# A change to a kernel

A Trainium2 kernel in Tile for eight cores. Each change is traced through the code before it is run; then its result is given, and at the end why.

## The reference

~~~python
import numpy as np
import jax
import jax.numpy as jnp
def _softmax(x, axis=-1):
    return jax.nn.softmax(x, axis=axis)
def _gelu(x):
    return jax.nn.gelu(x, approximate=True)
def _silu(x):
    return jax.nn.silu(x)
def _sigmoid(x):
    return jax.nn.sigmoid(x)
def _layernorm(x, axis=-1, eps=1e-05):
    m = jnp.mean(x, axis=axis, keepdims=True)
    v = jnp.var(x, axis=axis, keepdims=True)
    return (x - m) / jnp.sqrt(v + eps)
def _scatter_add(tgt, idx, src, axis=0):
    return tgt.at[idx].add(src)
def _segment_sum(src, seg, n):
    return jax.ops.segment_sum(src, seg, n)
kernel_name = 'mk_macaron_d1_jaxref_r2_50e679'
def setup_float32(seed: int=0):
    np.random.seed(seed)
    _w = jnp.asarray
    def _L0_attn_setup():
        import jax, jax.numpy as jnp
        import numpy as np
        DIM = 512
        HEADS = 16
        HEAD_DIM = DIM // HEADS
        K = 13
        NS = K // 2
        SCALE = HEAD_DIM ** (-0.5)
        key = jax.random.key(0)
        ks = jax.random.split(key, 5)
        B, L = (2, 2048)
        x = jax.random.normal(ks[0], (B, L, DIM), jnp.float32)
        qkv_w = jax.random.normal(ks[1], (3 * DIM, DIM), jnp.float32) * 0.02
        qkv_b = jnp.zeros((3 * DIM,), jnp.float32)
        rpb = jax.random.normal(ks[2], (HEADS, 2 * K - 1), jnp.float32) * 0.02
        proj_w = jax.random.normal(ks[3], (DIM, DIM), jnp.float32) * 0.02
        proj_b = jnp.zeros((DIM,), jnp.float32)
        return dict(x=x, qkv_w=qkv_w, qkv_b=qkv_b, rpb=rpb, proj_w=proj_w, proj_b=proj_b)
    _L0_attn_in = _L0_attn_setup()
    def _L0_ffn_setup():
        import jax, jax.numpy as jnp
        import numpy as np
        BLOCK_SIZE = 32
        FP6_E2M3_MAX = 7.5
        def _build_fp6_e2m3_grid():
            vals = set()
            for bits in range(64):
                s = bits >> 5 & 1
                e = bits >> 3 & 3
                m = bits & 7
                v = m / 8.0 if e == 0 else (1.0 + m / 8.0) * 2.0 ** (e - 1)
                vals.add(-v if s else v)
            return np.array(sorted(vals), dtype=np.float32)
        _GRID = jnp.asarray(_build_fp6_e2m3_grid())
        def _nearest_on_grid(x, grid):
            idx = jnp.clip(jnp.searchsorted(grid, x), 0, grid.shape[0] - 1)
            idx_lo = jnp.maximum(idx - 1, 0)
            v_hi = grid[idx]
            v_lo = grid[idx_lo]
            return jnp.where(jnp.abs(x - v_lo) <= jnp.abs(x - v_hi), v_lo, v_hi)
        def _mx_quantize(t, eps=1e-30):
            rows, K = t.shape
            blocks = t.reshape(rows, K // BLOCK_SIZE, BLOCK_SIZE)
            scales = jnp.maximum(jnp.max(jnp.abs(blocks), axis=-1) / FP6_E2M3_MAX, eps)
            q = _nearest_on_grid(blocks / scales[..., None], _GRID)
            return (q, scales)
        key = jax.random.key(0)
        k1, k2, k3 = jax.random.split(key, 3)
        x = jax.random.normal(k1, (8, 4096, 512), dtype=jnp.float32)
        weight = jax.random.normal(k2, (512, 512), dtype=jnp.float32) * 0.02
        bias = jax.random.normal(k3, (512,), dtype=jnp.float32) * 0.02
        return {'x': x, 'weight': weight, 'bias': bias}
    _L0_ffn_in = _L0_ffn_setup()
    _d = {'L0_attn_x': _L0_attn_in['x'], 'L0_attn_qkv_w': _L0_attn_in['qkv_w'], 'L0_attn_qkv_b': _L0_attn_in['qkv_b'], 'L0_attn_rpb': _L0_attn_in['rpb'], 'L0_attn_proj_w': _L0_attn_in['proj_w'], 'L0_attn_proj_b': _L0_attn_in['proj_b'], 'L0_ffn_weight': _L0_ffn_in['weight'], 'L0_ffn_bias': _L0_ffn_in['bias']}
    _x0 = _d['L0_attn_x']
    _d['L0_attn_x'] = jax.random.normal(jax.random.fold_in(jax.random.key(0), 1), (4, 4096, 512), dtype=_x0.dtype)
    del _x0
    return _d
def reference_float32(L0_attn_x, L0_attn_qkv_w, L0_attn_qkv_b, L0_attn_rpb, L0_attn_proj_w, L0_attn_proj_b, L0_ffn_weight, L0_ffn_bias):
    def _L0_attn_ref(x, qkv_w, qkv_b, rpb, proj_w, proj_b):
        import jax, jax.numpy as jnp
        import numpy as np
        DIM = 512
        HEADS = 16
        HEAD_DIM = DIM // HEADS
        K = 13
        NS = K // 2
        SCALE = HEAD_DIM ** (-0.5)
        B, L, C = x.shape
        qkv = (x @ qkv_w.T + qkv_b).reshape(B, L, 3, HEADS, HEAD_DIM).transpose(2, 0, 3, 1, 4)
        q, k, v = (qkv[0] * SCALE, qkv[1], qkv[2])
        i = jnp.arange(L)
        ni = jnp.clip(i - NS, 0, L - K)
        pi = NS + jnp.where(i < NS, NS - i, 0) + jnp.where(i + NS >= L, L - i - 1 - NS, 0)
        j = jnp.arange(K)
        nbr = ni[:, None] + j[None, :]
        bidx = pi[:, None] + j[None, :]
        kg = k[:, :, nbr, :]
        vg = v[:, :, nbr, :]
        attn = jnp.einsum('bhld,bhlkd->bhlk', q, kg) + rpb[:, bidx][None]
        attn = jax.nn.softmax(attn, axis=-1)
        out = jnp.einsum('bhlk,bhlkd->bhld', attn, vg)
        out = out.transpose(0, 2, 1, 3).reshape(B, L, C)
        return out @ proj_w.T + proj_b
    def _L0_ffn_ref(x, weight, bias):
        import jax, jax.numpy as jnp
        import numpy as np
        BLOCK_SIZE = 32
        FP6_E2M3_MAX = 7.5
        def _build_fp6_e2m3_grid():
            vals = set()
            for bits in range(64):
                s = bits >> 5 & 1
                e = bits >> 3 & 3
                m = bits & 7
                v = m / 8.0 if e == 0 else (1.0 + m / 8.0) * 2.0 ** (e - 1)
                vals.add(-v if s else v)
            return np.array(sorted(vals), dtype=np.float32)
        _GRID = jnp.asarray(_build_fp6_e2m3_grid())
        def _nearest_on_grid(x, grid):
            idx = jnp.clip(jnp.searchsorted(grid, x), 0, grid.shape[0] - 1)
            idx_lo = jnp.maximum(idx - 1, 0)
            v_hi = grid[idx]
            v_lo = grid[idx_lo]
            return jnp.where(jnp.abs(x - v_lo) <= jnp.abs(x - v_hi), v_lo, v_hi)
        def _mx_quantize(t, eps=1e-30):
            rows, K = t.shape
            blocks = t.reshape(rows, K // BLOCK_SIZE, BLOCK_SIZE)
            scales = jnp.maximum(jnp.max(jnp.abs(blocks), axis=-1) / FP6_E2M3_MAX, eps)
            q = _nearest_on_grid(blocks / scales[..., None], _GRID)
            return (q, scales)
        batch_shape = x.shape[:-1]
        in_features = x.shape[-1]
        x2 = x.astype(jnp.float32).reshape(-1, in_features)
        w2 = weight.astype(jnp.float32)
        xq, xs = _mx_quantize(x2)
        wq, ws = _mx_quantize(w2)
        xd = (xq * xs[..., None]).reshape(x2.shape)
        wd = (wq * ws[..., None]).reshape(w2.shape)
        out = xd @ wd.T + bias
        return out.reshape(*batch_shape, -1)
    x = L0_attn_x
    x = x + 0.5 * _L0_ffn_ref(_layernorm(x, axis=-1), L0_ffn_weight, L0_ffn_bias)
    x = x + _L0_attn_ref(_layernorm(x, axis=-1), L0_attn_qkv_w, L0_attn_qkv_b, L0_attn_rpb, L0_attn_proj_w, L0_attn_proj_b)
    x = x + 0.5 * _L0_ffn_ref(_layernorm(x, axis=-1), L0_ffn_weight, L0_ffn_bias)
    return x
_drawn_inputs = setup_float32
def setup_float32(seed=0):
    import zlib
    import numpy as np
    out = dict(_drawn_inputs(seed))
    spreads = {'L0_attn_qkv_b': (0.0, 0.1), 'L0_attn_proj_b': (0.0, 0.1)}
    factors = {'L0_attn_rpb': 48.072, 'L0_ffn_bias': 3.017}
    for name, (base, spread) in spreads.items():
        noise = np.random.default_rng([zlib.crc32(name.encode()), seed]).standard_normal(out[name].shape)
        drawn = base * np.exp(spread * noise) if base else spread * noise
        out[name] = jnp.asarray(drawn.astype(out[name].dtype))
    for name, factor in factors.items():
        out[name] = (out[name] * factor).astype(out[name].dtype)
    return out
def setup_inputs():
    return {k: jnp.asarray(v).astype(jnp.bfloat16) for k, v in setup_float32(0).items()}
def reference(**inputs):
    out = reference_float32(**{k: v.astype(jnp.float32) for k, v in inputs.items()})
    return jax.tree.map(lambda v: v.astype(jnp.bfloat16), out)
~~~

## The kernel

This version passes the check below.

~~~python
import concourse.bass as bass
from concourse import mybir
from concourse.libnrt import PhysicalAddress, get_dma_mask_from_physical, logical_to_physical_core_id
from concourse.masks import make_identity
A = mybir.AluOpType
F32 = mybir.dt.float32
BF = mybir.dt.bfloat16
I16 = mybir.dt.int16
ET = mybir.EngineType
ACT = mybir.ActivationFunctionType
AX = mybir.AxisListType.X
NTOK = 16384
OWN = 2048
HALO = 6
LOC = OWN + 2 * HALO
QH = 52
QP = 2 * QH
NB = 10
KPAD = 2092
QPAD = NB * 2 * QP
SCALE = 32 ** -0.5
EPS = 1e-5
def input_shard_spec():
    return {}
def kernel(tc, ins, outs):
    nc = tc.nc
    xin = ins["L0_attn_x"].rearrange("b l d -> (b l) d")
    wqkv, bqkv = ins["L0_attn_qkv_w"], ins["L0_attn_qkv_b"]
    rpb, wp, bp = ins["L0_attn_rpb"], ins["L0_attn_proj_w"], ins["L0_attn_proj_b"]
    wf, bf = ins["L0_ffn_weight"], ins["L0_ffn_bias"]
    out = outs[0].rearrange("b l d -> (b l) d")
    pid = nc.partition_id()
    import contextlib
    with contextlib.ExitStack() as es:
        ec = es.enter_context
        const = ec(tc.sbuf_pool(name="const", bufs=1))
        big = ec(tc.sbuf_pool(name="big", bufs=1))
        wk = ec(tc.sbuf_pool(name="wk", bufs=2))
        wa = ec(tc.sbuf_pool(name="wa", bufs=3))
        w4 = ec(tc.sbuf_pool(name="w4", bufs=4))
        sm = ec(tc.sbuf_pool(name="sm", bufs=6))
        cp = ec(tc.sbuf_pool(name="cp", bufs=4))
        xld = ec(tc.sbuf_pool(name="xld", bufs=5))
        pmm = ec(tc.psum_pool(name="pmm", bufs=2))
        ptr = ec(tc.psum_pool(name="ptr", bufs=2))
        psS = ec(tc.psum_pool(name="psS", bufs=2))
        pso = ec(tc.psum_pool(name="pso", bufs=2))
        def perm_view(ap):
            return ap.rearrange("p (b j) -> p j b", b=16)
        def jb(ap):
            return ap.rearrange("p (j b) -> p j b", b=16)
        ec(tc.manual_schedule(engines={ET.Pool}))
        gath = nc.dram_tensor("gath", [8, 8, 128, 1024], BF)
        xnT = big.tile([128, 4, KPAD], BF, name="xnT")
        QT = big.tile([128, 4, QPAD], BF, name="QT")
        KT = big.tile([128, 4, KPAD], BF, name="KT")
        aT = QT
        x1 = big.tile([128, 16, 512], BF, name="x1")
        x1h = big.tile([128, 512], BF, name="x1h")
        nc.gpsimd.memset(xnT[:, :, LOC:KPAD], 0.0)
        nc.gpsimd.memset(QT[:, :, OWN:QPAD], 0.0)
        nc.gpsimd.memset(KT[:, :, LOC:KPAD], 0.0)
        wfn = QT[:, :, 512:1024]
        for rt in range(4):
            nc.sync.dma_start(out=wfn[:, rt, :], in_=wf[:, :].rearrange("(b j) i -> j b i", j=32)[8 * rt:8 * rt + 8])
        xcur = {}
        def load_x(g):
            t = xld.tile([128, 2, 512], BF, name="xs")
            nc.sync.dma_start(out=t[:], in_=xin[bass.ds(pid * OWN + 256 * g, 256), :].rearrange("(p t) d -> p t d", t=2))
            xcur[g] = t
        load_x(0)
        xh = big.tile([12, 512], BF, name="xh")
        nc.sync.dma_start(out=xh[0:6, :], in_=xin[bass.ds((pid + 7) % 8 * OWN + (OWN - 6), 6), :])
        nc.sync.dma_start(out=xh[6:12, :], in_=xin[bass.ds((pid + 1) % 8 * OWN, 6), :])
        load_x(1)
        load_x(2)
        wqn = {}
        def load_wq(c):
            wqn[c] = KT[:, :, 512 * c:512 * c + 512]
            nc.scalar.dma_start(out=wqn[c], in_=wqkv[512 * c:512 * c + 512, :].rearrange("(t p) d -> p t d", p=128))
        load_wq(0)
        bq = const.tile([128, 12], BF, name="bq")
        nc.scalar.dma_start(out=bq[:], in_=bqkv[:].rearrange("(t p) -> p t", p=128))
        brq = const.tile([1, 512], BF, name="brq")
        nc.scalar.dma_start(out=brq[:], in_=bqkv[0:512].unsqueeze(0))
        rp = const.tile([16, 25], BF, name="rp")
        nc.scalar.dma_start(out=rp[:], in_=rpb[:, :])
        brow = const.tile([128, 2, 512], BF, name="brow")
        nc.scalar.dma_start(out=brow[:, 0, :], in_=bf[:].unsqueeze(0).broadcast_to([128, 512]))
        nc.scalar.dma_start(out=brow[:, 1, :], in_=bp[:].unsqueeze(0).broadcast_to([128, 512]))
        load_wq(1)
        load_wq(2)
        wpn = QT[:, :, 0:512]
        for rt in range(4):
            nc.sync.dma_start(out=wpn[:, rt, :], in_=wp[:, :].rearrange("(b j) i -> j b i", j=32)[8 * rt:8 * rt + 8])
        ident = const.tile([128, 128], BF, name="ident")
        make_identity(nc, ident[:])
        mhalf = const.tile([128, 1], F32, name="mhalf")
        nc.vector.memset(mhalf[:], -0.5)
        bqf = const.tile([128, 12], F32, name="bqf")
        nc.vector.tensor_copy(bqf[:], bq[:])
        hb = const.tile([128, 512], BF, name="hb")
        NV = 3
        vbuf = []
        for i in range(NV):
            vb = big.tile([128, 16, 33], BF, name=f"vb{i}")
            nc.gpsimd.memset(vb[:, :, 32:33], 1.0)
            vbuf.append(vb)
        NE = 6
        ebuf = []
        en = [0]
        for i in range(NE):
            eb = big.tile([128, 428], BF, name=f"eb{i}")
            nc.gpsimd.memset(eb[:, 416:428], 1.0)
            ebuf.append(eb)
        tmid = big.tile([128, 4, 4, QH], BF, name="tmid")
        tfull = big.tile([128, 4, 4, 6], BF, name="tfull")
        tfirst = big.tile([128, 4, 4, QH], BF, name="tfirst")
        tlast = big.tile([128, 4, 4, QH], BF, name="tlast")
        def tables():
            N = 128
            scr = [nc.dram_tensor(f"scr{k}", [16, 64, N], BF) for k in range(2)]
            er = const.tile([16, 2, N], BF, name="er")
            nc.gpsimd.memset(er[:], 0.0)
            exr = const.tile([16, 25], BF, name="exr")
            nc.scalar.activation(exr[:], rp[:], ACT.Exp)
            rev = const.tile([16, 25], BF, name="rev")
            for idx in range(25):
                nc.gpsimd.tensor_copy(rev[:, 24 - idx:25 - idx], exr[:, idx:idx + 1])
            nc.gpsimd.tensor_copy(er[:, 0, 0:1], rev[:, 18:19])
            nc.gpsimd.tensor_copy(er[:, 0, N - 12:N], rev[:, 6:18])
            nc.gpsimd.tensor_copy(er[:, 1, 0:7], rev[:, 18:25])
            nc.gpsimd.tensor_copy(er[:, 1, N - 18:N], rev[:, 0:18])
            for k in range(2):
                nc.sync.dma_start(out=scr[k][:, :, :], in_=er[:, k, :].unsqueeze(1).broadcast_to([16, 64, N]))
            def toep(s, i0, n, j):
                flat = s[:, :, :].rearrange("h a n -> h (a n)")
                v = flat[:, 0:64 * (N - 1)].rearrange("h (p m) -> p h m", m=N - 1)
                return v[:, :, i0:i0 + n].rearrange("p (r j) m -> p r j m", j=4)[:, :, j, :]
            for j in range(4):
                for half in range(2):
                    nc.sync.dma_start(out=tmid[64 * half:64 * half + 64, j, :, :], in_=toep(scr[0], 0, QH, j))
                    nc.sync.dma_start(out=tfull[64 * half:64 * half + 64, j, :, :], in_=toep(scr[1], 14 * half, 6, j))
            pm = const.tile([128, 1], F32, name="pm")
            nc.gpsimd.memset(pm[:], 1.0)
            def keep(p0, lo, hi):
                nc.gpsimd.affine_select(out=pm[p0:p0 + 64, :], in_=pm[p0:p0 + 64, :], pattern=[[0, 1]], compare_op=A.is_ge,
                                        fill=0.0, base=-lo, channel_multiplier=1)
                nc.gpsimd.affine_select(out=pm[p0:p0 + 64, :], in_=pm[p0:p0 + 64, :], pattern=[[0, 1]], compare_op=A.is_ge,
                                        fill=0.0, base=hi, channel_multiplier=-1)
            keep(0, 6, 18)
            keep(64, 13, 25)
            return pm
        def tables2(pm):
            var = big.tile([128, 2, 16, 6], BF, name="var")
            nc.vector.tensor_scalar(var[:, 0, :, :], tfull[:].rearrange("p j r i -> p (j r) i"), pm[:, 0:1], None, A.mult)
            for half, i0 in ((0, 0), (1, 14)):
                nc.vector.tensor_copy(var[64 * half:64 * half + 64, 1, :, :],
                                      tmid[64 * half:64 * half + 64].rearrange("p j r i -> p (j r) i")[:, :, i0:i0 + 6])
            sel = big.tile([128, 16, 6], BF, name="sel")
            nc.sync.dma_start(out=sel[0:64, :, :], in_=var[0:64, bass.ds(pid % 2, 1), :, :].rearrange("p o c i -> p (o c) i"))
            nc.sync.dma_start(out=sel[64:128, :, :], in_=var[64:128, bass.ds((pid + 1) % 2, 1), :, :].rearrange("p o c i -> p (o c) i"))
            nc.vector.tensor_copy(tfirst[:], tmid[:])
            nc.vector.tensor_copy(tlast[:], tmid[:])
            nc.vector.tensor_copy(tfirst[0:64].rearrange("p j r i -> p (j r) i")[:, :, 0:6], sel[0:64, :, :])
            nc.vector.tensor_copy(tlast[64:128].rearrange("p j r i -> p (j r) i")[:, :, 14:20], sel[64:128, :, :])
        def quant1(y, P, G):
            am = sm.tile([128, 2, 16], F32, name="am")[0:P, 0:G, :]
            nc.vector.tensor_reduce(am, y[0:P, 0:G, :].rearrange("p g (j b) -> p g b j", b=16), AX, A.max, apply_absolute_value=True)
            yield
            a = sm.tile([128, 2, 16], F32, name="a")[0:P, 0:G, :]
            nc.vector.tensor_scalar(a, am, 1.0 / 7.5, 1e-30, A.mult, A.max)
            rf = sm.tile([128, 2, 16], F32, name="rf")[0:P, 0:G, :]
            nc.vector.reciprocal(rf, a)
            d = sm.tile([128, 2, 16], BF, name="d")[0:P, 0:G, :]
            nc.vector.tensor_copy(d, rf)
            yield
            return am, a, d
        def quant2(st, y, am, a, d, P, G, rstd=None, post=1.0, veng=None):
            veng = veng or nc.gpsimd
            v = (w4 if st else wa).tile([128, 2, 512], BF, name=f"v{st}")
            for g in range(G):
                veng.tensor_tensor(jb(v[0:P, g, :]), jb(y[0:P, g, :]), d[:, g, :].unsqueeze(1).broadcast_to([P, 32, 16]), A.mult)
            sb = sm.tile([128, 2, 16], BF, name="sb")
            sbv = sb[0:P, 0:G, :]
            if rstd is not None:
                s = sm.tile([128, 2, 16], F32, name="s")[0:P, 0:G, :]
                nc.gpsimd.tensor_tensor(s, am, rstd[0:P, 0:G].unsqueeze(2).broadcast_to([P, G, 16]), A.mult)
                nc.gpsimd.tensor_scalar(sbv, s, 1e-30, None, A.max)
            else:
                nc.gpsimd.tensor_scalar(sbv, a, post, None, A.mult)
            yield
            vv = v[0:P, 0:G, :]
            Mv = wk.tile([128, 2, 512], BF, name="M")[0:P, 0:G, :]
            nc.vector.tensor_scalar(Mv.bitcast(I16), vv.bitcast(I16), 0x7f80, 0x40, A.bitwise_and, A.bitwise_or)
            nc.vector.tensor_scalar(Mv, Mv, 1.5, 16.0, A.max, A.mult)
            yield
            nc.vector.tensor_tensor(vv, vv, Mv, A.add)
            nc.vector.tensor_tensor(vv, vv, Mv, A.subtract)
            yield
            for g in range(G):
                nc.vector.tensor_tensor(jb(v[0:P, g, :]), jb(v[0:P, g, :]), sbv[:, g, :].unsqueeze(1).broadcast_to([P, 32, 16]), A.mult)
            yield
            return v
        def run(*gens):
            live = [g for g in gens if g is not None]
            while live:
                for g in list(live):
                    try:
                        next(g)
                    except StopIteration:
                        live.remove(g)
        wfT = const.tile([128, 4, 512], BF, name="wfT")
        wqT = const.tile([128, 4, 1536], BF, name="wqT")
        wpT = const.tile([128, 4, 512], BF, name="wpT")
        def prep_wf(g):
            y = wk.tile([128, 2, 512], BF, name="y1")
            for u in range(2):
                nc.scalar.copy(jb(y[:, u, :]), perm_view(wfn[:, 2 * g + u, :]))
            yield
            q = yield from quant1(y, 128, 2)
            wd = yield from quant2(1, y, *q, 128, 2, None, post=0.5, veng=nc.vector)
            for u in range(2):
                ps = ptr.tile([128, 4, 128], BF, name="tr")
                for k in range(4):
                    nc.tensor.transpose(ps[:, k, :], wd[:, u, 128 * k:128 * k + 128], ident[:])
                nc.scalar.copy(wfT[:, :, 128 * (2 * g + u):128 * (2 * g + u) + 128], ps[:])
                yield
        def prep_wq(c):
            for rt in range(4 * c, 4 * c + 4):
                src = wk.tile([128, 512], BF, name="wpm")
                nc.scalar.copy(jb(src[:]), perm_view(wqn[c][:, rt % 4, :]))
                ps = ptr.tile([128, 4, 128], BF, name="tr")
                for k in range(4):
                    nc.tensor.transpose(ps[:, k, :], src[:, 128 * k:128 * k + 128], ident[:])
                nc.scalar.copy(wqT[:, :, 128 * rt:128 * rt + 128], ps[:])
                yield
        bpe = const.tile([128, 512], BF, name="bpe")
        def prep_wp():
            for rt in range(4):
                ps = ptr.tile([128, 4, 128], BF, name="tr")
                for k in range(4):
                    nc.tensor.transpose(ps[:, k, :], wpn[:, rt, 128 * k:128 * k + 128], ident[:])
                nc.scalar.copy(wpT[:, :, 128 * rt:128 * rt + 128], ps[:])
                yield
            bvb = wk.tile([128, 4, 128], BF, name="bvb")
            nc.gpsimd.tensor_copy(bvb[:], bq[:, 8:12].unsqueeze(2).broadcast_to([128, 4, 128]))
            ps = pmm.tile([128, 512], F32, name="mm")
            for k in range(4):
                nc.tensor.matmul(ps[:], lhsT=bvb[:, k, :], rhs=wpT[:, k, :], start=(k == 0), stop=(k == 3))
            nc.vector.tensor_tensor(jb(bpe[:]), jb(ps[:]), perm_view(brow[:, 1, :]), A.add)
            yield
        def rstd_from(vals, P, G, scale, eps):
            with tc.high_priority(offset=400):
                ve = sm.tile([128, 2], F32, name="ve")
                nc.gpsimd.tensor_scalar(ve[0:P, 0:G], vals, scale, eps, A.mult, A.add)
                rs = sm.tile([128, 2], F32, name="rs")
                nc.gpsimd.tensor_tensor(rs[0:P, 0:G], ve[0:P, 0:G], mhalf[0:P, 0:1].broadcast_to([P, G]), A.pow)
            return rs
        Q2 = 7.5 * 7.5
        def ffn_mm(st, xd, P, G):
            ps = ptr.tile([128, 4, 2, 128], BF, name="tr")
            for g in range(G):
                for k in range(4):
                    nc.tensor.transpose(ps[:, k, g, 0:P], xd[0:P, g, 128 * k:128 * k + 128], ident[0:P, 0:P])
            xT = wk.tile([128, 4, 2, 128], BF, name=f"xT{st}")
            with tc.high_priority(offset=300):
                nc.scalar.copy(xT[:, :, 0:G, 0:P], ps[:, :, 0:G, 0:P])
            yield
            for g in range(G):
                po = pmm.tile([128, 512], F32, name="mm")
                for k in range(4):
                    nc.tensor.matmul(po[0:P, :], lhsT=xT[:, k, g, 0:P], rhs=wfT[:, k, :], start=(k == 0), stop=(k == 3))
                yield g, po
        res = {}
        def A1(g):
            halo = g < 0
            P, G = (12, 1) if halo else (128, 2)
            def src(u):
                return xh[:, :] if halo else xcur[g][:, u, :]
            mv = sm.tile([128, 2, 2], F32, name="mv")
            y = wk.tile([128, 2, 512], BF, name="y0")
            nm = sm.tile([128, 2], F32, name="nm")
            for u in range(G):
                st = sm.tile([128, 6], F32, name="st")
                nc.vector.bn_stats(st[0:P, :], src(u))
                nc.vector.bn_aggr(mv[0:P, u, :], st[0:P, :])
            nc.vector.tensor_scalar(nm[0:P, 0:G], mv[0:P, 0:G, 0], -1.0, None, A.mult)
            yield
            for u in range(G):
                nc.scalar.activation(jb(y[0:P, u, :]), perm_view(src(u)), ACT.Identity, bias=nm[0:P, u:u + 1])
            yield
            q = yield from quant1(y, P, G)
            res["A1", g] = (y, mv, q, src)
        def A1b(g, veng=None):
            P, G = (12, 1) if g < 0 else (128, 2)
            y, mv, q, src = res.pop(("A1", g))
            rs = rstd_from(mv[0:P, 0:G, 1], P, G, Q2, Q2 * EPS)
            xd = yield from quant2(0, y, *q, P, G, rs, veng=veng)
            xb = wk.tile([128, 2, 512], BF, name="xb")
            for u in range(G):
                nc.gpsimd.tensor_tensor(jb(xb[0:P, u, :]), perm_view(src(u)), jb(hb[0:P, :]), A.add)
            res["A", g] = (xd, xb)
            yield
        def A2(g):
            halo = g < 0
            P, G = (12, 1) if halo else (128, 2)
            xd, xb = res.pop(("A", g))
            sums = sm.tile([128, 2], F32, name="sums")
            ssq = sm.tile([128, 2], F32, name="ssq")
            nm2 = sm.tile([128, 2], F32, name="nm2")
            dsts = [x1h[0:P, :]] if halo else [x1[:, 2 * g + u, :] for u in range(G)]
            for it in ffn_mm(0, xd, P, G):
                if it is None:
                    yield
                    continue
                u, po = it
                with tc.high_priority(offset=300):
                    nc.vector.scalar_tensor_tensor(dsts[u], po[0:P, :], 1.0, xb[0:P, u, :], A.mult, A.add, accum_out=sums[0:P, u:u + 1])
                yield
            nc.vector.tensor_scalar(nm2[0:P, 0:G], sums[0:P, 0:G], -1.0 / 512, None, A.mult)
            for u in range(G):
                jk = wk.tile([128, 512], BF, name="jk")
                nc.scalar.activation(jk[0:P, :], dsts[u], ACT.Square, bias=nm2[0:P, u:u + 1], accum_out=ssq[0:P, u:u + 1])
            res["A2", g] = (dsts, nm2, ssq)
            yield
        def A2b(g):
            P, G = (12, 1) if g < 0 else (128, 2)
            dsts, nm2, ssq = res.pop(("A2", g))
            rs2 = rstd_from(ssq[0:P, 0:G], P, G, 1.0 / 512, EPS)
            yield
            xn = wk.tile([128, 2, 512], BF, name="xn")
            for u in range(G):
                with tc.high_priority(offset=300):
                    nc.vector.tensor_scalar(xn[0:P, u, :], dsts[u], nm2[0:P, u:u + 1], rs2[0:P, u:u + 1], A.add, A.mult)
            yield
            res["X", g] = (xn, dsts)
        def A3(g):
            halo = g < 0
            P, G = (12, 1) if halo else (128, 2)
            xn, dsts = res.pop(("X", g))
            ps = ptr.tile([128, 4, 2, 128], BF, name="tr")
            for u in range(G):
                for k in range(4):
                    nc.tensor.transpose(ps[:, k, u, 0:P], xn[0:P, u, 128 * k:128 * k + 128], ident[0:P, 0:P])
            if halo:
                nc.scalar.copy(xnT[:, :, 0:6], ps[:, :, 0, 0:6])
                nc.scalar.copy(xnT[:, :, OWN + 6:OWN + 12], ps[:, :, 0, 6:12])
            else:
                c = 6 + 256 * g
                with tc.high_priority(offset=300):
                    nc.scalar.copy(xnT[:, :, c:c + 256].rearrange("q k (p u) -> q k p u", u=2), ps[:].rearrange("q k u p -> q k p u"))
                for u in range(G):
                    with tc.high_priority(offset=-300):
                        nc.gpsimd.tensor_tensor(dsts[u], dsts[u], bpe[:], A.add)
            yield
        def B(g):
            c0, n = 6 + 256 * g, 256
            for r2 in range(2):
                ps = pmm.tile([128, 2, 256], F32, name="mm")
                for rr in range(2):
                    r = 2 * r2 + rr
                    for k in range(4):
                        nc.tensor.matmul(ps[:, rr, :], lhsT=wqT[:, k, 128 * r:128 * r + 128], rhs=xnT[:, k, c0:c0 + n],
                                         start=(k == 0), stop=(k == 3))
                for rr in range(2):
                    r = 2 * r2 + rr
                    with tc.high_priority(offset=300):
                        nc.scalar.activation(QT[:, r, c0 - 6:c0 - 6 + n], ps[:, rr, :], ACT.Identity, bias=bqf[:, r:r + 1])
                yield
                ps = pmm.tile([128, 2, 256], F32, name="mm")
                for rr in range(2):
                    r = 4 + 2 * r2 + rr
                    for k in range(4):
                        nc.tensor.matmul(ps[:, rr, :], lhsT=wqT[:, k, 128 * r:128 * r + 128], rhs=xnT[:, k, c0:c0 + n],
                                         start=(k == 0), stop=(k == 3))
                with tc.high_priority(offset=300):
                    nc.scalar.copy(KT[:, 2 * r2:2 * r2 + 2, c0:c0 + n], ps[:])
                yield
        def Bhalo():
            ps = pmm.tile([128, 4, 2, 6], F32, name="mm")
            for r in range(4):
                for e, c0 in enumerate((0, OWN + 6)):
                    for k in range(4):
                        nc.tensor.matmul(ps[:, r, e, :], lhsT=wqT[:, k, 512 + 128 * r:512 + 128 * r + 128],
                                         rhs=xnT[:, k, c0:c0 + 6], start=(k == 0), stop=(k == 3))
            for e, c0 in enumerate((0, OWN + 6)):
                nc.scalar.copy(KT[:, :, c0:c0 + 6], ps[:, :, e, :])
            yield
        def C(b):
            Es = []
            vbs = []
            for pr in range(2):
                q0 = QP * (2 * b + pr)
                vb = vbuf[(2 * b + pr) % NV]
                ps = pmm.tile([128, 512], F32, name="mm")
                for k in range(4):
                    for half in range(2):
                        s0 = q0 + QH * half
                        nc.tensor.matmul(ps[64 * half:64 * half + 64, :], lhsT=xnT[:, k, s0:s0 + 64],
                                         rhs=wqT[:, k, 1024:1536], start=(k == 0), stop=(k == 3))
                with tc.high_priority(offset=300):
                    nc.scalar.copy(vb[:, :, 0:32], ps[:].rearrange("p (h d) -> p h d", h=16))
                vbs.append(vb)
                yield
            for jp in range(2):
                sp = [psS.tile([128, 2, 4, QH], F32, name="S") for _ in range(2)]
                for pr in range(2):
                    for r in range(4):
                        for half in range(2):
                            s0 = QP * (2 * b + pr) + QH * half
                            for jj in range(2):
                                j = 2 * jp + jj
                                nc.tensor.matmul(sp[jj][64 * half:64 * half + 64, pr, r, :],
                                                 lhsT=KT[32 * j:32 * j + 32, r, s0:s0 + 64],
                                                 rhs=QT[32 * j:32 * j + 32, r, s0:s0 + QH], start=True, stop=True)
                yield
                for jj in range(2):
                    j = 2 * jp + jj
                    Ef = ebuf[en[0] % NE]
                    en[0] += 1
                    E = Ef[:, 0:416].rearrange("p (a r q) -> p a r q", a=2, r=4)
                    with tc.high_priority(offset=300):
                        nc.scalar.activation(E, sp[jj][:], ACT.Exp, scale=SCALE)
                    if b in (0, NB - 1):
                        for pr in range(2):
                            tab = tfirst if (b == 0 and pr == 0) else (tlast if (b == NB - 1 and pr == 1) else tmid)
                            nc.vector.tensor_tensor(E[:, pr], E[:, pr], tab[:, j], A.mult)
                    else:
                        with tc.high_priority(offset=300):
                            nc.vector.tensor_tensor(E, E, tmid[:, j].unsqueeze(1).broadcast_to([128, 2, 4, QH]), A.mult)
                    Es.append(Ef)
                    yield
            for pr in range(2):
                q0 = QP * (2 * b + pr)
                at = wk.tile([128, 16, 32], BF, name="at")
                for hf in range(2):
                    po = pso.tile([128, 8, 33], F32, name="po")
                    for hh in range(8):
                        h = 8 * hf + hh
                        j, r = h % 4, h // 4
                        for half in range(2):
                            e0 = QH * (4 * pr + r)
                            nc.tensor.matmul(po[64 * half:64 * half + 64, hh, :], lhsT=Es[j][64 * half:64 * half + 64, e0:e0 + 64],
                                             rhs=vbs[pr][64 * half:64 * half + 64, h, :], start=True, stop=True)
                    rc = sm.tile([128, 8], F32, name="rc")
                    with tc.high_priority(offset=300):
                        nc.vector.reciprocal(rc[:], po[:, :, 32])
                    with tc.high_priority(offset=300):
                        nc.vector.tensor_tensor(at[:, 8 * hf:8 * hf + 8, :], po[:, :, 0:32],
                                                rc[:].unsqueeze(2).broadcast_to([128, 8, 32]), A.mult)
                    yield
                ps2 = ptr.tile([128, 4, 128], BF, name="tr")
                for k in range(4):
                    nc.tensor.transpose(ps2[:, k, :], at[:, 4 * k:4 * k + 4, :].rearrange("p h d -> p (h d)"), ident[:])
                for half in range(2):
                    with tc.high_priority(offset=300):
                        nc.scalar.copy(aT[:, :, q0 + QH * half:q0 + QH * half + QH], ps2[:, :, 64 * half:64 * half + QH])
                yield
        def D1(t2):
            G = 2
            sums = sm.tile([128, 2], F32, name="sums")
            ssq = sm.tile([128, 2], F32, name="ssq")
            nm2 = sm.tile([128, 2], F32, name="nm2")
            x2 = w4.tile([128, 2, 512], BF, name="x2")
            y = wk.tile([128, 2, 512], BF, name="y1")
            for g in range(G):
                t = 2 * t2 + g
                ps = pmm.tile([128, 512], F32, name="mm")
                for k in range(4):
                    nc.tensor.matmul(ps[:], lhsT=aT[:, k, 256 * t2 + g:256 * t2 + 256:2], rhs=wpT[:, k, :], start=(k == 0), stop=(k == 3))
                with tc.high_priority(offset=300):
                    nc.vector.scalar_tensor_tensor(x2[:, g, :], ps[:], 1.0, x1[:, t, :], A.mult, A.add, accum_out=sums[:, g:g + 1])
                yield
            nc.vector.tensor_scalar(nm2[:, 0:G], sums[:, 0:G], -1.0 / 512, None, A.mult)
            for g in range(G):
                nc.vector.tensor_scalar(y[:, g, :], x2[:, g, :], nm2[:, g:g + 1], None, A.add)
                jk = wk.tile([128, 512], BF, name="jk")
                nc.scalar.activation(jk[:], x2[:, g, :], ACT.Square, bias=nm2[:, g:g + 1], accum_out=ssq[:, g:g + 1])
            yield
            q = yield from quant1(y, 128, G)
            res["D1", t2] = (y, ssq, q, x2)
        def D1b(t2, veng=None):
            y, ssq, q, x2 = res.pop(("D1", t2))
            rs = rstd_from(ssq[:, 0:2], 128, 2, Q2 / 512, Q2 * EPS)
            xd = yield from quant2(1, y, *q, 128, 2, rs, veng=veng)
            for g in range(2):
                nc.gpsimd.tensor_tensor(x2[:, g, :], x2[:, g, :], hb[:], A.add)
            res["D", t2] = (xd, x2)
            yield
        def D2(t2):
            xd, x2 = res.pop(("D", t2))
            mine = cp.tile([128, 2, 512], BF, name="mine")
            for it in ffn_mm(1, xd, 128, 2):
                if it is None:
                    yield
                    continue
                g, po = it
                with tc.high_priority(offset=300):
                    nc.vector.tensor_tensor(mine[:, g, :].rearrange("p (b j) -> p j b", b=16), jb(po[:]), jb(x2[:, g, :]), A.add)
                yield
            pending[t2] = mine
            yield
        pending = {}
        def send():
            rows = out[:, :].rearrange("(r c p t) d -> r c p (t d)", r=8, c=8, t=2)
            for arm in tc.SwitchCoreId([ET.Pool, ET.SP]):
                rank, base = arm.logical % 8, arm.logical - arm.logical % 8
                pas = [PhysicalAddress.from_phys(logical_to_physical_core_id(base + r, arm.node_id_4), node_id=arm.node_id_4)
                       for r in range(8)]
                masks = [get_dma_mask_from_physical(p.phys, pas[0].phys) for p in pas]
                for c, mine in pending.items():
                    if rank:
                        cc.remote_dma(gath[c, rank], mine[:].rearrange("p t d -> p (t d)"), remote_sem=cc.sems[c],
                                      pid=pas[0].pnc, routing_id=pas[0].rid, dma_engine_mask=masks[rank])
                    else:
                        if c == 0:
                            cc.wait_entry_barrier(synchronizes=[gath[:, :, :, :]])
                        nc.sync.dma_start(out=rows[0, c], in_=mine[:].rearrange("p t d -> p (t d)"))
                        cc.wait_inc(cc.sems[c], sum(m.bit_count() for m in masks[1:]), acquire=[gath[:, :, :, :]])
                        nc.sync.dma_start(out=rows[1:8, c], in_=gath[c, 1:8])
            pending.clear()
        def chain(*gens):
            for g in gens:
                yield from g
        pm = tables()
        run(prep_wf(0), prep_wf(1), A1(0), prep_wq(0))
        nc.gpsimd.tensor_scalar(jb(hb[:]), perm_view(brow[:, 0, :]), 0.5, None, A.mult)
        run(A1b(0, nc.vector), A1(1), prep_wq(1))
        run(A2(0), A1b(1, nc.vector), A1(-1), prep_wq(2))
        run(A2b(0), A1b(-1), A1(2), prep_wp())
        run(A2(-1))
        run(chain(A2b(-1), A3(-1)))
        tables2(pm)
        cc = ec(tc.collective(replica_groups=[list(range(8))], shared_outs=[gath[:, :, :, :]], sems=8))
        bat = {2: [0], 3: [1], 4: [2], 5: [3], 6: [4, 5], 7: [6], 8: [7], 9: [8, 9]}
        for s in range(1, 12):
            if s + 2 < 8:
                load_x(s + 2)
            if s == 2:
                run(Bhalo())
            gens = []
            if 1 <= s <= 8:
                if s > 1:
                    gens.append(chain(A2b(s - 1), A3(s - 1), B(s - 1)))
                else:
                    gens.append(chain(A3(0), B(0)))
            gens += [D2(s - 6)] if 6 <= s <= 11 else []
            gens += [A1b(s + 1)] if s + 1 <= 7 else []
            gens += [D1b(s - 5)] if 5 <= s <= 10 else []
            if s in bat:
                gens.append(chain(*[C(b) for b in bat[s]]))
            if s <= 7:
                gens.append(A2(s))
            if s == 11:
                gens += [D1b(6, nc.vector), D1b(7)]
            gens += [D1(t) for t in ([6, 7] if s == 10 else [s - 4] if 4 <= s <= 9 else [])]
            if s + 2 <= 7:
                gens.append(A1(s + 2))
            run(*gens)
            if pending:
                send()
        for t in (6, 7):
            run(D2(t))
            send()
        def cols(c, u):
            return slice(c + u, c + 256, 2)
        def logits_bounded():
            bd = const.tile([128, 128], BF, name="bd")
            nc.gpsimd.memset(bd[:], 0.0)
            for j in range(4):
                nc.gpsimd.memset(bd[32 * j:32 * j + 32, 32 * j:32 * j + 32], 1.0)
            bl = wk.tile([1, 512], BF, name="jk")
            nc.scalar.activation(bl[:], brq[:], ACT.Copy, scale=0.125)
            def mm4(lhs, rhs):
                ps = pmm.tile([128, 4, 128], F32, name="mm")
                for r in range(4):
                    nc.tensor.matmul(ps[:, r, :], lhsT=lhs[:, r, :], rhs=rhs[:, r, :], start=True, stop=True)
                return ps
            def keep(ps, name):
                t = wk.tile([128, 4, 128], BF, name=name)
                nc.vector.tensor_copy(t[:], ps[:])
                return t
            gr = []
            for o, name in ((0, "xn"), (512, "xb")):
                ps = pmm.tile([128, 4, 128], F32, name="mm")
                for r in range(4):
                    w = slice(o + 128 * r, o + 128 * r + 128)
                    for k in range(4):
                        nc.tensor.matmul(ps[:, r, :], lhsT=wqT[:, k, w], rhs=wqT[:, k, w], start=(k == 0), stop=(k == 3 and o > 0))
                    if o == 0:
                        nc.tensor.matmul(ps[:, r, :], lhsT=bl[:, w], rhs=bl[:, w], start=False, stop=True)
                t = wk.tile([128, 4, 128], BF, name=name)
                nc.vector.tensor_tensor(t[:], ps[:], bd[:].unsqueeze(1).broadcast_to([128, 4, 128]), A.mult)
                gr.append(t)
            gq, gk = gr
            m, mt = keep(mm4(gq, gk), "y0"), keep(mm4(gk, gq), "y1")
            for _ in range(2):
                m, mt = keep(mm4(mt, m), "y0"), keep(mm4(m, mt), "y1")
            col = const.tile([128, 2], F32, name="col")
            nc.vector.memset(col[:], 0.0)
            jk = wk.tile([128, 4, 128], BF, name="xb")
            nc.vector.scalar_tensor_tensor(jk[:], m[:], 1.0, mt[:], A.mult, A.mult, accum_out=col[:, 0:1])
            ra = sm.tile([16, 1], F32, name="ra")
            nc.vector.tensor_reduce(ra[:], rp[:], AX, A.max, apply_absolute_value=True)
            nc.vector.tensor_scalar(col[0:16, 1:2], ra[:], 20.0, None, A.is_le)
            ones = const.tile([128, 1], F32, name="ones")
            nc.vector.memset(ones[:], 1.0)
            ps = pmm.tile([1, 2], F32, name="mm")
            nc.tensor.matmul(ps[:], lhsT=ones[:], rhs=col[:], start=True, stop=True)
            ok = sm.tile([1, 2], F32, name="ok")
            nc.vector.tensor_scalar(ok[:, 0:1], ps[:, 0:1], (50.0 / (576 * SCALE * 1.1)) ** 16, None, A.is_le)
            nc.vector.tensor_scalar(ok[:, 1:2], ps[:, 1:2], 15.5, None, A.is_ge)
            flag = const.tile([1, 1], mybir.dt.int32, name="flag")
            nc.vector.tensor_tensor(flag[:], ok[:, 0:1], ok[:, 1:2], A.mult)
            return flag
        def true_max_path():
            L, NSTEP = 4096, 116
            tab = [x1[:, 4 * t:4 * t + 4, :].rearrange("p a (c k) -> p (a c) k", k=128) for t in range(3)]
            scr = nc.dram_tensor("scrq", [16, 128, 256], BF)
            row = const.tile([16, 256], BF, name="row")
            nc.vector.memset(row[:], 0.0)
            nc.vector.tensor_copy(row[:, 0:13], rp[:, 12:25])
            nc.vector.tensor_copy(row[:, 244:256], rp[:, 0:12])
            nc.sync.dma_start(out=scr[:, :, :], in_=row[:].unsqueeze(1).broadcast_to([16, 128, 256]))
            flat = scr[:, :, :].rearrange("h a n -> h (a n)")[:, 0:128 * 255].rearrange("h (p m) -> p h m", m=255)
            def mask(t, lo, hi, sign):
                v = tab[t][:, :, lo:hi]
                nc.gpsimd.affine_select(out=v, in_=v, pattern=[[0, 16], [sign, hi - lo]], compare_op=A.is_ge,
                                        fill=-1e30, base=6 + sign * lo, channel_multiplier=-sign)
            for t, (lo, hi) in enumerate(((13, 128), (0, 128), (0, 128))):
                nc.sync.dma_start(out=tab[t], in_=flat[:, :, 0:128])
                mask(t, lo, hi, -1)
                mask(t, 0, 115 if t == 2 else 128, 1)
            def windows(b0, b1, ts, rngs):
                t = xld.tile([128, 2, 512], BF, name="xs")
                for u, base in enumerate((b0, b1)):
                    nc.sync.dma_start(out=t[:, u, :], in_=xin[bass.ds(base, 128), :])
                xcur[7] = t
                run(chain(A1(7), A1b(7), A2(7), A2b(7), A3(7), B(7)))
                for u in range(2):
                    kc, qc = cols(6 + 1792, u), cols(1792, u)
                    ps = pmm.tile([128, 512], F32, name="mm")
                    for k in range(4):
                        nc.tensor.matmul(ps[:], lhsT=xnT[:, k, kc], rhs=wqT[:, k, 1024:1536], start=(k == 0), stop=(k == 3))
                    nc.scalar.copy(vbuf[u][:, :, 0:32], ps[:].rearrange("p (h d) -> p h d", h=16))
                    at = wk.tile([128, 16, 32], BF, name="at")
                    for j in range(4):
                        sp = psS.tile([128, 4, 128], F32, name="S")
                        for r in range(4):
                            nc.tensor.matmul(sp[:, r, :], lhsT=QT[32 * j:32 * j + 32, r, qc], rhs=KT[32 * j:32 * j + 32, r, kc],
                                             start=True, stop=True)
                        s = wk.tile([128, 4, 128], F32, name="y0")
                        nc.vector.scalar_tensor_tensor(s[:], sp[:], SCALE, tab[ts[u]][:, j:16:4, :], A.mult, A.add)
                        mx = sm.tile([128, 4], F32, name="mx")
                        nc.vector.tensor_reduce(mx[:], s[:], AX, A.max)
                        nc.vector.tensor_tensor(s[:], s[:], mx[:].unsqueeze(2).broadcast_to([128, 4, 128]), A.subtract)
                        pr = wk.tile([128, 4, 128], BF, name="jk")
                        nc.scalar.activation(pr[:], s[:], ACT.Exp)
                        pT = ptr.tile([128, 4, 128], BF, name="tr")
                        for r in range(4):
                            nc.tensor.transpose(pT[:, r, :], pr[:, r, :], ident[:])
                        pTs = wk.tile([128, 4, 128], BF, name="xn")
                        nc.vector.tensor_copy(pTs[:], pT[:])
                        po = pso.tile([128, 4, 33], F32, name="po")
                        for r in range(4):
                            nc.tensor.matmul(po[:, r, :], lhsT=pTs[:, r, :], rhs=vbuf[u][:, 4 * r + j, :], start=True, stop=True)
                        rc = sm.tile([128, 4], F32, name="rc")
                        nc.vector.reciprocal(rc[:], po[:, :, 32])
                        nc.vector.tensor_tensor(at[:, j:16:4, :], po[:, :, 0:32], rc[:].unsqueeze(2).broadcast_to([128, 4, 32]), A.mult)
                    ps2 = ptr.tile([128, 4, 128], BF, name="tr")
                    for k in range(4):
                        nc.tensor.transpose(ps2[:, k, :], at[:, 4 * k:4 * k + 4, :].rearrange("p h d -> p (h d)"), ident[:])
                    nc.scalar.copy(aT[:, :, qc], ps2[:])
                run(chain(D1(7), D1b(7), D2(7)))
                mine = pending.pop(7)
                for u, base in enumerate((b0, b1)):
                    lo, hi = rngs[u]
                    nc.sync.dma_start(out=out[bass.ds(base + lo, hi - lo), :], in_=mine[lo:hi, u, :])
            with tc.For_i(0, NTOK // L) as b:
                windows(b * L, b * L + (L - 128), (0, 2), ((0, 122), (6, 128)))
                with tc.For_i(0, 17) as i:
                    base = b * L + i * (2 * NSTEP)
                    windows(base + NSTEP, base + 2 * NSTEP, (1, 1), ((6, 122), (6, 122)))
        flag = logits_bounded()
        rv = nc.values_load(flag[0:1, 0:1], min_val=0, max_val=1)
        with tc.If(rv < 1):
            true_max_path()
~~~

## The check

Each version is built for the chip and then run in the instruction-level simulator with its race detector on. The run must end, and the outputs must be finite and agree with the reference within bounds. A version can fail by a data race, a semaphore race, a deadlock, NaN or inf, wrong values, a read of memory that it has not written, or a refusal by the build. The simulator fills memory that was never written with NaN and refuses most reads of bytes that still belong to an earlier tile. Tile gives a tile its slot at its first write; tiles of one tag take their slots in the order in which the code first writes them, while other ready work may be reordered; a deadlock over slots is found when the kernel is built.

## Change 1, to the kernel above

~~~diff
--- before.py
+++ after.py
@@ -18,6 +18,7 @@
 NB = 10
 KPAD = 2092
 QPAD = NB * 2 * QP
+NBC = 4
 SCALE = 32 ** -0.5
 EPS = 1e-5
 def input_shard_spec():
@@ -504,6 +505,13 @@
         pending = {}
         def send():
             rows = out[:, :].rearrange("(r c p t) d -> r c p (t d)", r=8, c=8, t=2)
+            for c in [c for c in pending if c < NBC]:
+                inc = cc.remote_dma_broadcast_einops(gath[c], pending.pop(c)[:].rearrange("p t d -> p (t d)"), remote_sem=cc.sems[c],
+                                                     repeat="R p f -> S R p f")
+                cc.wait_inc(cc.sems[c], inc, acquire=[gath[:, :, :, :]])
+                nc.sync.dma_start(out=rows[:, c], in_=gath[c])
+            if not pending:
+                return
             for arm in tc.SwitchCoreId([ET.Pool, ET.SP]):
                 rank, base = arm.logical % 8, arm.logical - arm.logical % 8
                 pas = [PhysicalAddress.from_phys(logical_to_physical_core_id(base + r, arm.node_id_4), node_id=arm.node_id_4)
@@ -514,7 +522,7 @@
                         cc.remote_dma(gath[c, rank], mine[:].rearrange("p t d -> p (t d)"), remote_sem=cc.sems[c],
                                       pid=pas[0].pnc, routing_id=pas[0].rid, dma_engine_mask=masks[rank])
                     else:
-                        if c == 0:
+                        if c == 0 and NBC == 0:
                             cc.wait_entry_barrier(synchronizes=[gath[:, :, :, :]])
                         nc.sync.dma_start(out=rows[0, c], in_=mine[:].rearrange("p t d -> p (t d)"))
                         cc.wait_inc(cc.sems[c], sum(m.bit_count() for m in masks[1:]), acquire=[gath[:, :, :, :]])
@@ -533,36 +541,36 @@
         run(chain(A2b(-1), A3(-1)))
         tables2(pm)
         cc = ec(tc.collective(replica_groups=[list(range(8))], shared_outs=[gath[:, :, :, :]], sems=8))
-        bat = {2: [0], 3: [1], 4: [2], 5: [3], 6: [4, 5], 7: [6], 8: [7], 9: [8, 9]}
-        for s in range(1, 12):
+        bat = {2: [0], 3: [1], 4: [2], 5: [3], 6: [4, 5], 7: [6, 7], 9: [9]}
+        for s in range(1, 11):
             if s + 2 < 8:
                 load_x(s + 2)
             if s == 2:
                 run(Bhalo())
             gens = []
             if 1 <= s <= 8:
-                if s > 1:
+                if s == 8:
+                    gens.append(chain(A2b(7), A3(7), B(7), C(8)))
+                elif s > 1:
                     gens.append(chain(A2b(s - 1), A3(s - 1), B(s - 1)))
                 else:
                     gens.append(chain(A3(0), B(0)))
-            gens += [D2(s - 6)] if 6 <= s <= 11 else []
+            if s == 10:
+                gens.append(chain(D1(7), D1b(7, nc.vector), D2(7)))
+                gens.append(chain(D1b(6), D2(6)))
             gens += [A1b(s + 1)] if s + 1 <= 7 else []
-            gens += [D1b(s - 5)] if 5 <= s <= 10 else []
+            gens += [chain(D1b(s - 5), D2(s - 5))] if 5 <= s <= 8 else []
+            gens += [chain(D1b(4), D2(4), D1b(5), D2(5))] if s == 9 else []
             if s in bat:
                 gens.append(chain(*[C(b) for b in bat[s]]))
             if s <= 7:
                 gens.append(A2(s))
-            if s == 11:
-                gens += [D1b(6, nc.vector), D1b(7)]
-            gens += [D1(t) for t in ([6, 7] if s == 10 else [s - 4] if 4 <= s <= 9 else [])]
+            gens += [D1(t) for t in ([4, 5] if s == 8 else [6] if s == 9 else [s - 4] if 4 <= s <= 7 else [])]
             if s + 2 <= 7:
                 gens.append(A1(s + 2))
             run(*gens)
             if pending:
                 send()
-        for t in (6, 7):
-            run(D2(t))
-            send()
         def cols(c, u):
             return slice(c + u, c + 256, 2)
         def logits_bounded():
~~~

### Trace

1. Hunks in order.
 - `NBC = 4`: a constant.
 - `send()` head: chunks 0 to 3 go by `remote_dma_broadcast_einops` into `gath[c]`, then `wait_inc` on `cc.sems[c]`, then a sync DMA of `gath[c]` to `rows[:, c]`, on every core.
 - `c == 0 and NBC == 0`: the explicit entry-barrier wait becomes dead code.
 - `bat` and the loop: C(7) moves to s=7, C(8) goes behind B(7) at s=8, and the loop ends at s=10. D1, D1b and D2 are regrouped (tags `y1`, `x2`, `v1`, `M`, `xT1`, `mine`, `mm`, `tr`; buffers QT/aT, KT, xnT).
 - The tail `for t in (6, 7)` with its D2 and `send` goes.

2. Does each C(b) come after the K and Q it reads? C(b) reads QT columns 208b to 208b+208, and KT and xnT up to 208b+104+52+64 = 208b+220. B(g) writes QT 256g to 256g+256 and KT 6+256g to 262+256g.
 - C(0) at s=2 needs 220; B(0) gives 262, and `Bhalo` gives 0 to 6.
 - C(5) at s=6 needs 1260; B(4) at s=5 gives 1286.
 - C(6) at s=7 needs 1468; B(5) at s=6 gives 1542.
 - C(7) at s=7 needs 1676, but B(5) stops at 1542, so B(6) of the same `run` is needed.

3. The interleaving of s=7 is therefore counted. `chain(A2b(6), A3(6), B(6))` yields 2+1+4 = 7 times, so it is exhausted in trip 8. `chain(C(6), C(7))` yields in C(6) 2 (V) + 2·(1+2) (S and E) + 2·(2+1) (output) = 14 times. C(7) starts in trip 15, so its reads are traced after B(6) and depend on it.
 C(8) needs 1884. It is literally behind B(7) (2054) in one chain. C(9) at s=9 needs 2092 = KPAD; 2054 to 2060 is halo, 2060 to 2092 the early memset. All of its reads are written.

4. Does D1(t) read aT before C has written it (aT is QT, so an early read would give Q)? D1(t) reads up to 256(t+1); C(b) finishes 208(b+1).
 - D1(0) at s=4: 256, C(1) at s=3 gives 416.
 - D1(3) at s=7: 1024, C(4) at s=6 gives 1040.
 - D1(4) at s=8: 1280, C(6) at s=7 gives 1456.
 - D1(5) at s=8: 1536, C(7) at s=7 gives 1664.
 - D1(6) at s=9: 1792, C(8) at s=8 gives 1872.
 - D1(7) at s=10: 2048, C(9) at s=9 gives 2080.
 Every D1 follows in an earlier `run`. The early move of C(7) is what allows D1(5) at s=8. C(8) and B(7) touch QT from 1664 upward, away from D1(4) and D1(5).

5. Are the `res` keys there when popped? D1b(0..3) run at s=5..8 after D1(0..3) at s=4..7. D1b(4), D1b(5) run at s=9 after s=8. D1b(6) at s=10 follows D1(6) at s=9. D1b(7) is chained behind D1(7). Each D2(t) is chained behind its D1b(t), which sets `res["D", t2]` before its last yield. Chunks 0 to 7 each occur once, so dropping the tail loses nothing.

6. Can a slot wait close a cycle, with Pool held to code order by `manual_schedule`? The tight tag is `y1` with 2 slots. A `y1` is last read by the `v` multiplies in the first step of D1b.
 - s=8: y1(3) is live. D1(4) takes the other slot. D1(5) needs y1(3)'s slot, and D1b(3) is ahead of it in `gens` and reads y1(3) in trip 1; D1(5) writes y in trip 3.
 - s=9: y1(4) and y1(5) are live. D1(6) writes in trip 3, and D1b(4) freed a slot in trip 1. D1b(5) comes later but holds the other slot only.
 - s=10: y1(6) is live and y1(5) has been freed; D1(7) takes the free slot.
 No first write comes before the last read it waits for.

7. Other tags. `x2` (4 slots): D1(4) needs x2(0), last read in D2(0) at s=5; D1(5) needs x2(1) from s=6; D1(7) needs x2(3) from s=8. `v1` (4) follows the same count or better. `M` (2): at most two quant2 run at once (A1b with D1b up to s=6, D1b(7) with D1b(6) at s=10), and each frees M one step after writing it. `xT1` (2): at most D2(6) and D2(7). `sm` tags (6): at s=8, `ssq` of A2(7), D1(3), D1(4) and D1(5) make four. PSUM tags `mm` and `tr` are written and drained within one step; for D2, `po` is consumed as soon as it is yielded. `S` takes both slots in one C, and two C never run side by side: 8 is absent from `bat`. These close.

8. `mine` (4 slots): mine(4) needs mine(0), read by the broadcast issued at the end of s=5; mine(7) needs mine(3), sent at s=8. The sends come earlier in the code. Popping from `pending` drops only a Python name; the tile's reader is already recorded.

9. Do the broadcasts hang across cores? At s=5..8 each core sends chunk c before its own `wait_inc(cc.sems[c], inc, ...)`, in the same order everywhere. Apart from the entry barrier (step 12), the send needs only local data and earlier waits. Every core therefore reaches its send of c, and no cycle forms.

10. Can two kinds of increment meet one wait? `cc.sems[0..3]` take broadcast increments only; `cc.sems[4..7]` take `remote_dma` increments from ranks 1 to 7 only, awaited on rank 0. There are 8 semaphores for 8 chunks, each waited once per core at most. The Trainium skill's page on DMA warns that two transfers in flight on one semaphore blur partial counts; here the wait is for the full returned `inc`, or the sum of seven masks, so no partial count is used.

11. Is `gath` read early or written over? Chunk c has its own `gath[c]`, with one slot per sender. The read of `gath[c]` follows the `acquire` on all of gath. This read includes the core's own slot, so the broadcast must cover the sender too; `"R p f -> S R p f"` names a full copy of R for every S, which fits. The body of that helper is not printed.

12. Entry barrier: in the passing code ranks 1 to 7 send without an explicit wait, and only rank 0, which never sends remotely, calls `wait_entry_barrier`. Now rank 0 also sends at c=0, through the collective object like the other ranks. Whether the broadcast form waits for the barrier by itself is not printed; no printed line shows otherwise.

13. Output: ranks other than 0 now write `rows[:, 0:4]` and never rows of chunks 4 to 7. Before, they wrote nothing, so the checked result comes from rank 0, which writes all rows: `rows[:, c]` for c<4, then `rows[0, c]` and `rows[1:8, c]`. Were `out` one buffer for all cores, these writes would collide; the full writes per core in `true_max_path` speak for a private one.

14. `send` at s=9 holds chunks 4, 5 and at s=10 chunks 6, 7. D2(6) finishes before D2(7), since D1(7) precedes the latter, so `pending` keeps one order on all cores. In rank 0's arm the second acquire follows the read of the first chunk's gath. This closes.

15. Weighing: no fault follows from the printed lines. The riskiest new accesses are C(7)'s reads of K columns 1542 to 1676, closed by the 7 yields of the B(6) chain against the 14 of C(6), and the broadcast into `gath[c]`, closed by `cc.wait_inc(cc.sems[c], inc, acquire=...)`. The remaining doubt is the broadcast helper and the dropped explicit barrier. The forecast is a pass.

Verdict before the run: it passes the check (chance of passing: 77 in 100).

### Result

The version passed the check.

## Why change 1 passed

A near version gave wrong values:

~~~text
AssertionError: relative error 4.264724e-02 > 2e-2
assert 0.04264724339567065 < 0.02
~~~

From that version to this one:

~~~diff
--- before.py
+++ after.py
@@ -19,4 +19,5 @@
 KPAD = 2092
 QPAD = NB * 2 * QP
+NBC = 4
 SCALE = 32 ** -0.5
 EPS = 1e-5
@@ -505,4 +506,11 @@
         def send():
             rows = out[:, :].rearrange("(r c p t) d -> r c p (t d)", r=8, c=8, t=2)
+            for c in [c for c in pending if c < NBC]:
+                inc = cc.remote_dma_broadcast_einops(gath[c], pending.pop(c)[:].rearrange("p t d -> p (t d)"), remote_sem=cc.sems[c],
+                                                     repeat="R p f -> S R p f")
+                cc.wait_inc(cc.sems[c], inc, acquire=[gath[:, :, :, :]])
+                nc.sync.dma_start(out=rows[:, c], in_=gath[c])
+            if not pending:
+                return
             for arm in tc.SwitchCoreId([ET.Pool, ET.SP]):
                 rank, base = arm.logical % 8, arm.logical - arm.logical % 8
@@ -515,5 +523,5 @@
                                       pid=pas[0].pnc, routing_id=pas[0].rid, dma_engine_mask=masks[rank])
                     else:
-                        if c == 0:
+                        if c == 0 and NBC == 0:
                             cc.wait_entry_barrier(synchronizes=[gath[:, :, :, :]])
                         nc.sync.dma_start(out=rows[0, c], in_=mine[:].rearrange("p t d -> p (t d)"))
@@ -534,5 +542,5 @@
         tables2(pm)
         cc = ec(tc.collective(replica_groups=[list(range(8))], shared_outs=[gath[:, :, :, :]], sems=8))
-        bat = {2: [0], 3: [1], 4: [2], 5: [3], 6: [4, 5], 7: [6], 8: [7, 8], 9: [9]}
+        bat = {2: [0], 3: [1], 4: [2], 5: [3], 6: [4, 5], 7: [6, 7], 9: [9]}
         for s in range(1, 11):
             if s + 2 < 8:
@@ -542,5 +550,7 @@
             gens = []
             if 1 <= s <= 8:
-                if s > 1:
+                if s == 8:
+                    gens.append(chain(A2b(7), A3(7), B(7), C(8)))
+                elif s > 1:
                     gens.append(chain(A2b(s - 1), A3(s - 1), B(s - 1)))
                 else:
~~~

It could most easily have broken at `D1(5)`, which shares s=8 with `D1(4)` and reads `aT` columns 1280 to 1536. `aT = QT`, so a column that no `C` has overwritten still holds Q, finite and already written.

`C(b)` finishes `aT` up to 208(b+1): `C(6)` gives 1456, `C(7)` 1664. The line that keeps it right is `7: [6, 7]`: `C(7)` is traced in the run before `D1(5)`.

The near version had `7: [6], 8: [7, 8]`. There `D1(5)` issues its matmuls in trips 1 and 2 of s=8, while `C(7)` writes its first `aT` columns in trip 11. Tile takes dependencies in code order, so the later copy waits for the read, and 80 columns (1456 to 1535) enter the projection as Q. That gives no race and no NaN, only "relative error 4.264724e-02 > 2e-2". The message names no columns; the order of the lines does.

Moving `C(7)` forward is safe because `B(6)`'s chain ends after 7 yields and `C(6)` takes 14, so K columns 1542 to 1676 are written first. `C(8)` stands behind `B(7)` in one chain.

For the sends, `wait_inc` holds this core's later accesses to `gath`, among them the copy to `rows`.

The trace in hindsight. The forecast was right. Step 4 decided it: 1536 against C(7)'s 1664, with "The early move of C(7) is what allows D1(5) at s=8"; the near run is what happens without that move. Step 15 ranked C(7)'s K reads and the broadcast as riskiest and left out D1(5), though its stated facts hold. Recounted, no step that the verdict rests on is false. One aside of step 7 is: at s=10 `D1b(6)` makes its 5 yields in trips 1 to 5 and `D1b(7)` starts in trip 6, so their `quant2` steps do not run at once in code order; the bound of two for `M` still holds. Steps 11 and 12 rested on the unprinted broadcast helper and entry barrier; the pass settles both for the simulator only. A chip was not run. That `wait_inc` itself executes nothing here fits step 9's absence of a cycle, which rests on each core's send of chunk c coming before what waits for its count.

To carry over. When stages of a hand-interleaved schedule move between runs and one buffer is reused in place (here `aT = QT`), compare for every consumer the last column it reads with the last column its producers have written earlier in code order; a consumer traced too early reads finite old data without a race.
